# A change to a kernel

A Trainium2 kernel in raw Bass. Each change is traced through the code before it is run; then its result is given, and at the end why.

## The inputs

The reference program's inputs, by name, type and shape:

~~~text
L0_attn_x: float32 [4, 512, 256]
L0_attn_wq: float32 [256, 256]
L0_attn_bq: float32 [256]
L0_attn_wk: float32 [256, 256]
L0_attn_bk: float32 [256]
L0_attn_wv: float32 [256, 256]
L0_attn_bv: float32 [256]
L0_attn_wg: float32 [256, 256]
L0_attn_bg: float32 [256]
L0_attn_wo: float32 [256, 256]
L0_attn_bo: float32 [256]
L0_attn_gn_w: float32 [256]
L0_attn_gn_b: float32 [256]
L0_attn_gamma: float32 [16]
L0_ffn_gate_kernel: float32 [256, 8]
L0_ffn_w0_kernel: float32 [8, 256, 512]
L0_ffn_w1_kernel: float32 [8, 256, 512]
L0_ffn_wo_kernel: float32 [8, 512, 256]
L0_c: float32 [4, 256]
L0_wmod: float32 [256, 1536]
~~~

## The kernel

This version passes the check below. Parts that the changes do not touch are left out, as marked.

~~~python
from contextlib import ExitStack
import concourse.bass as bass
from concourse import mybir
F32 = mybir.dt.float32
I32 = mybir.dt.int32
U32 = mybir.dt.uint32
ALU = mybir.AluOpType
ACT = mybir.ActivationFunctionType
AX = mybir.AxisListType
P = 128
B, S, D = 4, 512, 256
H, DH = 16, 16
FT = D // P
HPT = H // FT
NC = S // P
NTOK = B * S
E, F = 8, 512
# ... lines 18 to 20 left out
COMB, TOK, BAT, ROW = D, D + E, D + E + 1, D + E + 2
META = ROW - D
REGION = NTOK + P
PAD_ROW = E * REGION
N_TILES = (NTOK * TOPK + E * (P - 1)) // P
EARLY = 10
# ... lines 27 to 35 stand in the diff
    def __init__(self, items, banks, full, drained, later=()):
        self.names = [n for n, _ in items]
        self.who = [w for _, w in items]
        self.banks, self.full, self.drained, self.later = banks, full, drained, later
    def round(self, b, name):
        return b + 1 if name in self.later else b
    def bank(self, name):
        return self.banks[self.names.index(name) % 2]
    def filled(self, b, name):
        return self.round(b, name) * len(self.names) + (self.names.index(name) + 1)
    def drains(self, b, name):
        return self.count(self.round(b, name), self.names.index(name))
    def count(self, r, i):
        w = self.who[i]
        return self.drained[w], r * self.who.count(w) + (CREDIT + self.who[:i + 1].count(w))
    def free(self, b, name):
        i, r = self.names.index(name), self.round(b, name)
        if i >= 2:
            return self.count(r, i - 2)
        w = self.who[i - 2]
        return self.drained[w], r * self.who.count(w) + (CREDIT - (1 - i))
def adaln_block(nc, x, wq, bq, wk, bk, wv, bv, wg, bg, wo, bo, gn_w, gn_b, gamma,
                gate_k, w0, w1, wo_e, c, wmod, out):
    ctx = ExitStack()
    with ctx:
        def sb(name, shape, dt=F32):
            return ctx.enter_context(nc.sbuf_tensor(name, shape, dt))
        def sem(name):
            return ctx.enter_context(nc.semaphore(name))
# ... lines 65 to 69 left out
        wq_s, wk_s, wv_s, wg_s, wo_s = (sb(n, [P, FT, D]) for n in ("wq_s", "wk_s", "wv_s", "wg_s", "wo_s"))
# ... lines 71 to 76 left out
        bv_bc, bo_bc = sb("bv_bc", [P, D]), sb("bo_bc", [P, D])
        gam_bc = sb("gam_bc", [P, H])
        ident, tri, ones, blk, blkavg = (sb(n, [P, P]) for n in ("ident", "tri", "ones", "blk", "blkavg"))
# ... lines 80 to 91 left out
        st1, mv1 = sb("st1", [P, B * NC, 6]), sb("mv1", [P, B * NC, 2])
        ve1, rs1 = sb("ve1", [P, B * NC]), sb("rs1", [P, B * NC])
        xn = sb("xn", [P, NC, D])
        hT = sb("hT", [P, FT, S])
        qT, kT, qd = sb("qT", [P, FT, S]), sb("kT", [P, FT, S]), sb("qd", [P, FT, S])
        qx = sb("qx", [P, FT, HPT * P])
        vx = sb("vx", [P, NC, 2 * D])
# ... lines 99 to 108 left out
        st2, mv2, ve2, rs2 = sb("st2", [P, NC, 6]), sb("mv2", [P, NC, 2]), sb("ve2", [P, NC]), sb("rs2", [P, NC])
        h2 = sb("h2", [P, NC, ROW])
        h2T = hT
# ... lines 112 to 116 left out
        lg, mx, ix = sb("lg", [P, NC, E]), sb("mx", [P, NC, 8]), sb("ix", [P, NC, 8], U32)
# ... lines 118 to 140 left out
        ps = [ctx.enter_context(nc.psum_tensor(f"ps{i}", [P, 512], F32)) for i in range(8)]
# ... lines 142 to 146 left out
        front = Ring(FRONT, [ps[4], ps[5]], sem("front_full"), {"act": sem("front_act"), "dve": sem("front_dve")})
        tail = Ring(TAIL, [ps[6], ps[7]], sem("tail_full"), {"act": sem("tail_act"), "dve": sem("tail_dve")},
                    LATER)
# ... lines 150 to 161 left out
        scored, masked, pv_done, state_up = sems("scored masked pv_done state_up")
# ... lines 163 to 175 left out
        N_FRONT_CHAIN, N_TAIL_CHAIN = 4, 45
# ... lines 177 to 183 left out
        def run_steps(eng, step, first=0):
# ... lines 185 to 189 left out
            with eng.Fori(0, loops) as j:
                loop_loads[0] = 2 * j
                for s in range(EARLY, EARLY + 4):
                    step(4 * j + s, s)
            for i in range(EARLY + 4 * loops, N_TILES + 2):
                step(i, i)
        def table(i):
            return tabi[0] if isinstance(i, int) and i < EARLY else tabi[1]
        def heads(ap, pairs):
            base = [list(d) for d in ap.ap]
            return bass.AP(ap.tensor, ap.offset, [base[0], [4 * DH, pairs], [3 * DH, 2], [1, DH]])
        x_v = x.rearrange("b (t p) d -> b p t d", p=P)
        out_v = out[0:NTOK, :].rearrange("(b t p) d -> b p t d", p=P, t=NC)
        wk_v = lambda w: w.rearrange("(k p) n -> p k n", p=P)
        col = lambda v: v.rearrange("(k p) -> p k", p=P)
# ... lines 205 to 212 stand in the diff
            for s, v in pairs:
                eng.wait_ge(s, v)
            eng.sem_inc(passed, 1)
# ... lines 216 to 221 left out
        def _(sp):
# ... lines 223 to 251 left out
            def store_x(b, done_sem):
                wait(sp, tail.drains(b, "wo23"))
# ... lines 254 to 287 left out
        def _(pool):
            g = nc.gpsimd
            for t, value in ((ident[:, :], 0.0), (tri[:, :], 1.0), (blk[:, :], 1.0), (hmask[:, :], 1.0),
                             (tmpl[:, :], 0.0)):
                last = g.memset(t, value)
# ... lines 293 to 306 left out
            g.affine_select(out=hmask[:, :], in_=hmask[:, :], compare_op=ALU.is_ge, fill=0.0, base=DH - 1,
                            pattern=[[DH, HPT]], channel_multiplier=-1).then_inc(const_ready, 1)
# ... lines 309 to 318 left out
            def expand_q(b, c):
                if c == 0:
                    wait(pool, front.drains(b, "q0"))
                pool.wait_ge(scored, grp(b, 4 + 4 * (c - 1) + 2))
                q = qT[:, 0, c * P:(c + 1) * P].unsqueeze(1).broadcast_to([P, HPT, P])
                m = hmask[:, :].unsqueeze(2).broadcast_to([P, HPT, P])
                g.tensor_tensor(qx[:, 0, :].rearrange("p (h n) -> p h n", h=HPT), q, m, ALU.mult).then_inc(qx_pool, 1)
            def group_power(b):
                wait(pool, tail.drains(b, "gn"))
                power(grs[:, :], gve[:, :], FT, grstd)
            def modulate(b):
# ... lines 330 to 336 left out
                g.tensor_tensor(hv, hv, gsc[:, bass.ds(b, 1), D:2 * D].broadcast_to([P, NC, D]),
                                ALU.add).then_inc(h2_ready, 1)
            def scatter(b, tiles):
                if 0 in tiles:
                    settle(pool, [(idx_ready, b + 1), (row_ready, b + 1)], pool_passed)
                for t in tiles:
                    for k in range(TOPK):
                        g.indirect_dma_start(routed, bass.IndirectOffsetOnAxis(ap=idx[:, k, t:t + 1], axis=0),
                                             h2[:, t, :], None).then_inc(scattered, 16)
            def scatter_done(b):
                pool.wait_ge(scattered, 16 * (TOPK * NC) * b + 16 * (TOPK * NC))
                pool.sem_inc(h2_free, 1)
# ... lines 349 to 351 left out
            pool.sem_inc(h2_free, 1)
            pool.wait_ge(const_ready, CONSTS)
            expand_q(0, 0)
            pool.wait_ge(var1, 2)
            power(rs1[:, NC:B * NC], ve1[:, NC:B * NC], (B - 1) * NC, rstd1)
            for c in range(1, NC):
                expand_q(0, c)
            pool.wait_ge(gsc_in, 16)
            with pool.Fori(0, B - 1) as b:
                group_power(b)
                expand_q(b + 1, 0)
# ... lines 363 to 371 stand in the diff
                g.indirect_dma_start(gbr[s % 2], None, gb_dram, bass.IndirectOffsetOnAxis(
                    ap=meta[s % 4][:, BAT - D:BAT - D + 1].bitcast(I32), axis=0)).then_inc(gbr_in[s % 2], 16)
            def add_rows(i, s, first=False, last=False):
                if not last:
                    fetch_gb(i + 1, s + 1)
                if not first:
                    pool.wait_ge(added, 16 * i)
                    pool.sem_inc(added_ok, 1)
                settle(pool, [(y_done, i + 3)], pool_passed)
                g.indirect_dma_start(out, bass.IndirectOffsetOnAxis(
                    ap=meta[s % 4][:, TOK - D:TOK - D + 1].bitcast(I32), axis=0), ey[s % 2], None,
                    compute_op=ALU.add).then_inc(added, 16)
            pool.sem_inc(added_ok, 4)
# ... lines 385 to 403 left out
        def _(act):
# ... lines 405 to 409 left out
            act.dma_start(bv_bc[:, :], bv.partition_broadcast(P)).then_inc(small_in, 16)
            act.dma_start(bo_bc[:, :], bo.partition_broadcast(P)).then_inc(small_in, 16)
            act.dma_start(gam_bc[:, :], gamma.partition_broadcast(P)).then_inc(small_in, 16)
            for ft in range(FT):
                act.dma_start(gcol[:, ft:ft + 1], gamma[ft * HPT:(ft + 1) * HPT].unsqueeze(1).unsqueeze(2)
                              .broadcast_to([HPT, DH, 1])).then_inc(small_in, 16)
            act.wait_ge(modT_ready, 2)
            def features(b):
                for ft in range(FT):
                    act.wait_ge(front.full, front.filled(b, f"hT{ft}"))
                    a.activation(hT[:, ft, :], front.bank(f"hT{ft}")[:, :], ACT.Identity,
                                 scale=ca1T[:, ft, bass.ds(b, 1)], bias=saT[:, ft, bass.ds(b, 1)])\
                        .then_inc(front.drained["act"], 1)
            def bias(b, n, dst, vec):
                for ft in range(FT):
                    act.wait_ge(front.full, front.filled(b, f"{n}{ft}"))
                    a.activation(dst[:, ft, :], front.bank(f"{n}{ft}")[:, :], ACT.Identity,
                                 bias=vec[:, ft:ft + 1]).then_inc(front.drained["act"], 1)
            def gate(b):
                for ft in range(FT):
                    act.wait_ge(front.full, front.filled(b, f"g{ft}"))
                    a.activation(z[:, ft, :], front.bank(f"g{ft}")[:, :], ACT.Identity,
                                 bias=bg_s[:, ft:ft + 1]).then_inc(z_ready, 1)
                    a.activation(th[:, ft, :], front.bank(f"g{ft}")[:, :], ACT.Tanh, scale=0.5,
                                 bias=bgh_s[:, ft:ft + 1]).then_inc(front.drained["act"], 1)
            def expand_q(b, c):
                if c == 0:
                    wait(act, front.drains(b, "q1"))
                act.wait_ge(scored, grp(b, 4 + 4 * (c - 1) + 4))
                for h in range(HPT):
                    a.activation(qx[:, 1, h * P:(h + 1) * P], qT[:, 1, c * P:(c + 1) * P], ACT.Copy,
                                 scale=hmask[:, h:h + 1]).then_inc(qx_act, 1)
# ... lines 442 to 444 left out
                    a.activation(ro[:, ft, :], ret[ft][:, :], ACT.Identity, scale=gA[:, ft:ft + 1],
                                 bias=gB[:, ft:ft + 1]).then_inc(ro_ready, 1)
# ... lines 447 to 453 stand in the diff
            act.sem_inc(tail.drained["act"], CREDIT + 2)
            act.sem_inc(front.drained["act"], CREDIT)
            act.sem_inc(ro_ready, 2)
# ... lines 457 to 461 left out
            act.wait_ge(bgh_ready, 1)
            gate(0)
# ... lines 464 to 471 stand in the diff
                group_normed(b)
                bias(b + 1, "k", kT, bk_s)
                gate(b + 1)
                expand_q(b + 1, 0)
# ... lines 476 to 483 stand in the diff
                act.wait_ge(it_full, i + 3)
                act.wait_ge(dn_full, i + 1)
                a.copy(eit[s % 2], ps[5][:, :].rearrange("p (k n) -> p k n", k=KF)).then_inc(it_act, 1)
# ... lines 487 to 490 left out
            def act_step(i, s):
                if not (isinstance(i, int) and not 0 <= i - 1 < N_TILES):
                    turn_back(i - 1, s - 1)
                if not (isinstance(i, int) and i >= N_TILES):
# ... lines 495 to 504 left out
        def _(dve):
            v = nc.vector
            class Chain:
# ... lines 508 to 511 left out
                def inc(self, ins):
                    ins.then_inc(self.s, 1)
                    self.k += 1
                def value(self):
                    return self.s, self.b * self.per + self.k
                def wait(self):
                    dve.wait_ge(*self.value())
# ... lines 519 to 521 left out
                def end(self):
                    assert self.k == self.per, (self.s, self.k)
            setup, ln1, fr, tl, tb = (Chain(setup_chain, 0), Chain(ln1_chain, 0), Chain(front_chain, N_FRONT_CHAIN),
# ... lines 525 to 527 left out
            v.memset(ones[:, :], 1.0).then_inc(dve_const, 1)
# ... lines 529 to 554 left out
            def normed(b):
                for t in range(NC):
                    v.tensor_scalar(xn[:, t, :], tile_of_x(NC * b + t), mv1[:, bass.ds(NC * b + t, 1), 0],
                                    rs1[:, bass.ds(NC * b + t, 1)], ALU.subtract, ALU.mult).then_inc(xn_ready, 1)
# ... lines 559 to 563 left out
            v.tensor_scalar(ca1T[:, :, :], modT[:, FT:2 * FT, :], 1.0, None, ALU.add).then_inc(modT_ready, 1)
# ... lines 565 to 576 left out
            v.tensor_copy(gve[:, :], ones[:, 0:FT]).then_inc(modrow_ready, 1)
# ... lines 578 to 593 left out
            setup.inc(v.tensor_copy(tile_f[:, :], tile_i[:, :]))
            setup.wait()
            dve.sem_inc(front.drained["dve"], CREDIT)
            dve.sem_inc(tail.drained["dve"], CREDIT)
            dve.sem_inc(masked, 2)
            dve.sem_inc(setup_done, 1)
            for b in range(1, B):
                dve.wait_ge(x_in[b], 16)
            norm_stats(ln1, NC, (B - 1) * NC, NC, st1, mv1, ve1, var1)
            def decay_q(b):
                for ft in range(FT):
                    wait(dve, front.drains(b, f"q{ft}"))
                    v.tensor_tensor(qd[:, ft, :].rearrange("p (c n) -> p c n", c=NC),
# ... lines 607 to 637 stand in the diff
                    if c == 1 and isinstance(b, int) and b == 0:
                        dve.sem_inc(tail.drained["dve"], 1)
                    dst = stt if c else state
                    v.tensor_tensor(dst[:, :, :], tail.bank(n)[:, 0:D].rearrange("p (k n) -> p k n", k=FT),
                                    blk[:, :].unsqueeze(1).broadcast_to([P, FT, P]),
                                    ALU.mult).then_inc(tail.drained["dve"], 1)
                    if c:
                        wait(dve, tail.drains(b, n))
                        if c > 1:
                            dve.wait_ge(state_up, 4 * b + 2)
                        for ft in range(FT):
                            v.scalar_tensor_tensor(out=state[:, ft, :], in0=state[:, ft, :],
                                                   scalar=qdec[:, ft, P:P + 1], in1=stt[:, ft, :],
                                                   op0=ALU.mult, op1=ALU.add).then_inc(state_up, 1)
                for g in range(4):
                    n = 4 * c + g
                    dve.wait_ge(scored, grp(b, n) + (4 + 1))
                    dve.wait_ge(pv_done, grp(b, n) + 1)
# ... lines 656 to 663 stand in the diff
                for ft in range(FT):
                    tl.inc(v.bn_stats(gst[:, ft, :], ret[ft][:, :]))
                settle(dve, [tl.value()], dve_passed)
                tl.inc(v.bn_aggr(gmv[:, 0, :], gst[:, 0, :]))
                v.bn_aggr(gmv[:, 1, :], gst[:, 1, :]).then_inc(gn_stat, 1)
                dve.wait_ge(gn_full, b + 1)
                gb_ = tail.bank("gn")
# ... lines 671 to 673 left out
                dve.wait_ge(tail.full, tail.filled(b, "gn"))
                v.scalar_tensor_tensor(out=gve[:, :], in0=gb_[:, 8:8 + FT], scalar=EPS, in1=gav[:, :, 1],
                                       op0=ALU.add, op1=ALU.add).then_inc(tail.drained["dve"], 1)
# ... lines 677 to 689 left out
            def attention_out(b):
                for n, t0 in (("wo01", 0), ("wo23", 2)):
                    dve.wait_ge(tail.full, tail.filled(b, n))
                    att = tail.bank(n)[:, :].rearrange("p (t d) -> p t d", t=2)
                    tl.link(v.tensor_tensor(att, att, bo_bc[:, :].unsqueeze(1).broadcast_to([P, 2, D]), ALU.add))
                    tl.link(v.tensor_tensor(att, att, gsc[:, bass.ds(b, 1), 0:D].broadcast_to([P, 2, D]), ALU.mult))
                    xv = xs[:, bass.ds(NC * b + t0, 2), :]
                    v.tensor_tensor(xv, xv, att, ALU.add).then_inc(tail.drained["dve"], 1)
            def second_stats(b):
                settle(dve, [tail.drains(b, "wo23")], dve_passed)
                norm_stats(tl, NC * b, NC, 0, st2, mv2, ve2, var2)
            def second_norm(b):
                dve.wait_ge(rstd2, b + 1)
                dve.wait_ge(h2_free, b + 1)
# ... lines 704 to 718 stand in the diff
                tl.link(v.tensor_copy(ixf[:, :, :], ix[:, :, 0:TOPK]))
                for k in range(TOPK):
                    tl.inc(v.tensor_tensor(oh[:, k, :, :], erow[:, :].unsqueeze(1).broadcast_to([P, NC, E]),
# ... lines 722 to 727 stand in the diff
                                     batid[:, bass.ds(NC * b, NC)]))
                dve.wait_ge(vt_ready, b + 1)
                for k, sg in ((0, 0.25), (1, -0.25)):
                    tl.inc(v.tensor_scalar(pk[:, k, :], vt[:, :], sg, 0.25, ALU.mult, ALU.add))
                tl.wait()
                for k in range(TOPK):
                    tl.inc(v.tensor_tensor(cmb[:, k, :, :], oh[:, k, :, :],
                                           pk[:, k, :].unsqueeze(2).broadcast_to([P, NC, E]), ALU.mult))
                tl.wait()
                v.tensor_tensor(h2[:, :, COMB:COMB + E], cmb[:, 0, :, :], cmb[:, 1, :, :],
# ... lines 738 to 749 stand in the diff
                    tl.inc(v.tensor_tensor(posk[:, k, :, :], oh[:, k, :, :], pos[:, :, :], ALU.mult))
                tl.wait()
                tl.link(v.tensor_reduce(posf[:, :, :], posk[:, :, :, :], AX.X, ALU.add))
# ... lines 753 to 779 stand in the diff
                    tb.link(v.tensor_tensor(padr[:, :], carry[0:1, 0, :], ebase[0:1, :], ALU.add))
                    v.tensor_copy(padi[:, :], padr[:, :]).then_inc(pad_ready, 1)
                else:
                    tb.link(v.memset(done[:, :], 0.0))
                    v.tensor_scalar(base0[:, :], ecol[:, :], float(REGION), float(-PAD_ROW), ALU.mult, ALU.add)\
                        .then_inc(pad_early, 1)
            def tiles_before(rnd):
                dve.wait_ge(table_pe, 3 * rnd + 1)
                tb.link(v.tensor_scalar(cnti[:, :], table_ps[0:E, 0:1], float(P - 1) * rnd, None, ALU.add))
                tb.link(v.tensor_scalar(cnti[:, :], cnti[:, :], 7, None, ALU.logical_shift_right))
                tb.link(v.tensor_copy(tlf[:, :], cnti[:, :]))
                v.tensor_tensor(tls[:, :], tlf[:, :], done[:, :], ALU.subtract).then_inc(tls_ready, 1)
            def tile_columns(rnd):
                dve.wait_ge(table_pe, 3 * rnd + 2)
                dve.wait_ge(tls_ready, 2 * rnd + 1)
                tb.link(v.tensor_scalar(stc[:, :], table_ps[0:E, 1:2], float(EARLY * rnd), None, ALU.add))
                tb.inc(v.tensor_tensor(enc[:, :], stc[:, :], tls[:, :], ALU.add))
                tb.link(v.scalar_tensor_tensor(out=bas[:, :], in0=stc[:, :], scalar=float(-P), in1=base0[:, :],
                                               op0=ALU.mult, op1=ALU.add))
                tb.inc(v.tensor_scalar(ge, tile_f[:, :], stc[:, 0:1], None, ALU.is_ge))
                tb.link(v.scalar_tensor_tensor(out=bas[:, :], in0=done[:, :], scalar=float(P), in1=bas[:, :],
                                               op0=ALU.mult, op1=ALU.add))
                tb.inc(v.scalar_tensor_tensor(out=ine, in0=tile_f[:, :], scalar=enc[:, 0:1], in1=ge,
                                              op0=ALU.is_lt, op1=ALU.mult))
                tb.link(v.tensor_scalar(row0, tile_f[:, :], float(P), bas[:, 0:1], ALU.mult, ALU.add))
                if not rnd:
                    tb.link(v.tensor_scalar(done[:, :], stc[:, :], -1.0, float(EARLY), ALU.mult, ALU.add))
                    tb.link(v.scalar_tensor_tensor(out=done[:, :], in0=done[:, :], scalar=0.0, in1=tls[:, :],
                                                   op0=ALU.max, op1=ALU.min))
                tb.link(v.tensor_tensor(tab[:, 0, :], row0, ine, ALU.mult))
                v.tensor_scalar(tab[:, 1, :], ine, ecol[:, 0:1], None, ALU.mult).then_inc(tls_ready, 1)
            def table_rows(rnd):
                dve.wait_ge(table_pe, 3 * rnd + 3)
                if rnd:
                    tb.link(v.tensor_copy(tabi[1][:, :, 0:EARLY], tabi[0][:, :, 0:EARLY]))
                lo, hi = (EARLY, N_TILES) if rnd else (0, EARLY)
                v.tensor_scalar(tabi[rnd][:, 0, lo:hi], table_ps[0:1, 128 + lo:128 + hi], float(PAD_ROW), None,
                                ALU.add).then_inc(tab_ready, 1)
                v.tensor_copy(tabi[rnd][:, 1, lo:hi], table_ps[0:1, 128 + N_TILES + lo:128 + N_TILES + hi])\
                    .then_inc(tab_ready, 1)
                dve.wait_ge(tab_ready, 2 * rnd + 2)
            def take_rows(i, s):
                dve.wait_ge(rt_full, i + 1)
                v.tensor_copy(rT[s % 2], ps[4][:, 0:D].rearrange("p (k n) -> p k n", k=FT)).then_inc(rt_dve, 1)
                dve.wait_ge(added_ok, i + 1)
                v.tensor_copy(meta[s % 4][:, :].bitcast(I32), rows[s % 2][:, D:ROW].bitcast(I32)).then_inc(row_used, 1)
            def silu_mul(i, s):
                dve.wait_ge(th_done, i + 1)
                v.scalar_tensor_tensor(out=eth[s % 2], in0=eth[s % 2], scalar=1.0, in1=up_ps[s % 2][0][:, :],
                                       op0=ALU.add, op1=ALU.mult).then_inc(in_done, 1)
# ... lines 830 to 842 left out
            def dve_step(i, s):
                const = isinstance(i, int)
# ... lines 845 to 852 left out
            b = B - 1
            dve.sem_inc(row_used, 2)
# ... lines 855 to 863 stand in the diff
            silu_mul(0, 0)
            hidden(0, 0)
            attention_out(b)
            wait(dve, tail.drains(b, "wo23"))
            dve.sem_inc(tail.drained["dve"], 1)
            silu_mul(1, 1)
            take_rows(2, 2)
            second_stats(b)
            second_norm(b)
# ... lines 873 to 882 stand in the diff
                elif i == 6:
                    tile_columns(1)
                elif i == 7:
                    table_rows(1)
            run_steps(dve, dve_step, first=8)
        @block.tensor
        def _(pe):
            mm, tr = nc.tensor.matmul, nc.tensor.transpose
            pe.wait_ge(silu_ready, 1)
            pe.wait_ge(const_ready, CONSTS)
            for k in range(FT):
                last = tr(ps[4][:, k * B:(k + 1) * B], c_t[:, k * P:(k + 1) * P], ident[0:B, 0:B])
            last.then_inc(setup_pe, 1)
            pe.wait_ge(silu_ready, 2)
            pe.wait_ge(wmod_in, 16)
            for m in range(2 * FT):
                for k in range(FT):
                    last = mm(ps[5][:, m * B:(m + 1) * B], wmod_s[:, k, m * P:(m + 1) * P], siluT[:, k, :],
                              start=k == 0, stop=k == FT - 1)
            last.then_inc(setup_pe, 1)
            for m in range(2):
                for k in range(FT):
                    last = mm(ps[2 + m][0:B, :], siluT[:, k, :], wmod_s[:, k, 512 * (m + 1):512 * (m + 2)],
                              start=k == 0, stop=k == FT - 1)
            last.then_inc(setup_pe, 1)
            pe.sem_inc(scored, 4)
            pe.sem_inc(pv_done, 4)
            pe.wait_ge(modT_ready, 2)
            def turn_x(b):
                for ft in range(FT):
                    n = f"hT{ft}"
                    if ft == 0:
                        pe.wait_ge(xn_ready, NC * b + NC)
                    wait(pe, front.free(b, n))
                    for t in range(NC):
                        last = tr(front.bank(n)[:, t * P:(t + 1) * P], xn[:, t, ft * P:(ft + 1) * P], ident[:, :])
                    last.then_inc(front.full, 1)
            def project(b, w, s, tiles=range(FT)):
                for ft in tiles:
                    n = f"{w}{ft}"
                    wait(pe, front.free(b, n))
                    for k in range(FT):
# ... lines 925 to 938 stand in the diff
                    for c in range(m):
                        for ft in range(FT):
# ... lines 941 to 952 stand in the diff
                        if isinstance(b, int) and b == 0:
# ... lines 954 to 959 stand in the diff
                if c < NC - 1:
                    n = f"st{c}"
                    wait(pe, tail.free(b, n))
                    for ft in range(FT):
# ... lines 964 to 969 stand in the diff
                        pe.wait_ge(qx_pool, NC * b + (c + 1))
                    elif g == 2:
                        pe.wait_ge(qx_act, NC * HPT * b + HPT * (c + 1))
                    pe.wait_ge(masked, grp(b, n) + 1)
                    mm(sc[n % 2][:, :], kT[:, ft, cs], qx[:, ft, (g % 2) * 512:(g % 2 + 1) * 512],
                       start=True, stop=True).then_inc(scored, 1)
                if between is not None:
                    between()
                for g in range(4):
                    n, ft = 4 * c + g, g // 2
                    pe.wait_ge(masked, grp(b, n) + (1 + 2))
                    for i in range(4):
                        j, q = (4 * (g % 2) + i) // 2, i % 2
                        at = ft * D + j * 4 * DH + q * 2 * DH
                        last = mm(ret[ft][32 * j:32 * j + 32, cs], vx[:, c, at:at + 2 * DH],
                                  sm[:, g, i * P:(i + 1) * P], start=c == 0 and q == 0, stop=q == 1,
                                  skip_group_check=True)
                    last.then_inc(pv_done, 1)
            def average(b):
                pe.wait_ge(gn_stat, b + 1)
                wait(pe, tail.free(b, "gn"))
                mm(tail.bank("gn")[:, 0:2 * FT], blkavg[:, :], gmv[:, :, :].rearrange("p k m -> p (k m)"),
                   start=True, stop=True).then_inc(gn_full, 1)
            def average_dev(b):
                pe.wait_ge(gn_dev, b + 1)
                mm(tail.bank("gn")[:, 8:8 + FT], blkavg[:, :], gd2[:, :], start=True, stop=True)\
                    .then_inc(tail.full, 1)
            def out_rows(b):
                pe.wait_ge(prod_ready, 2 * b + 2)
                for n, t0 in (("wo01", 0), ("wo23", 2)):
                    wait(pe, tail.free(b, n))
                    for t in range(2):
                        for k in range(FT):
                            last = mm(tail.bank(n)[:, t * D:(t + 1) * D], ro[:, k, (t0 + t) * P:(t0 + t + 1) * P],
                                      wo_s[:, k, :], start=k == 0, stop=k == FT - 1)
                    last.then_inc(tail.full, 1)
            def turn_h2(b):
                pe.wait_ge(h2_ready, b + 1)
                for ft in range(FT):
                    n = f"h2T{ft}"
                    wait(pe, tail.free(b, n))
# ... lines 1011 to 1062 stand in the diff
                else:
                    pe.wait_ge(pad_early, 1)
                mm(table_ps[0:E, 0:1], carry[:, 0, :], ident[:, 0:1], start=True, stop=True).then_inc(table_pe, 1)
            def firsts(rnd):
                pe.wait_ge(tls_ready, 2 * rnd + 1)
                mm(table_ps[0:E, 1:2], tri[0:E, 0:E], tls[:, :], start=True, stop=True).then_inc(table_pe, 1)
            def fold(rnd):
                pe.wait_ge(tls_ready, 2 * rnd + 2)
                mm(table_ps[0:1, 128:128 + 2 * N_TILES], ones[0:E, 0:1], tab[:, :, :].rearrange("e a n -> e (a n)"),
# ... lines 1072 to 1074 left out
            def turn_rows(i, s):
# ... lines 1076 to 1078 left out
                for k in range(FT):
                    last = tr(ps[4][:, k * P:(k + 1) * P], rows[s % 2][:, k * P:(k + 1) * P], ident[:, :])
                last.then_inc(rt_full, 1)
            def up(i, s, e, which, done):
                for k in range(FT):
                    last = mm(up_ps[s % 2][which][:, :], rT[s % 2][:, k, :],
                              weights(e, (which * FT + k) * F, F), start=k == 0, stop=k == FT - 1)
                last.then_inc(done, 1)
            def turn_hidden(i, s):
                pe.wait_ge(in_done, 2 * i + 6)
                pe.wait_ge(it_act, i + 1)
                for k in range(KF):
                    last = tr(ps[5][:, k * P:(k + 1) * P], ein[s % 2][:, k * P:(k + 1) * P], ident[:, :])
                last.then_inc(it_full, 1)
            def down(i, s):
# ... lines 1094 to 1096 left out
                for k in range(KF):
                    last = mm(down_ps, eit[s % 2][:, k, :], weights(e, 2 * FT * F + k * D, D),
                              start=k == 0, stop=k == KF - 1)
                last.then_inc(dn_full, 1)
            def pe_step(i, s, between=None, before_down=None):
                const = isinstance(i, int)
                here = not (const and i >= N_TILES)
                before = not (const and not 0 <= i - 1 < N_TILES)
# ... lines 1105 to 1109 left out
                if between is not None:
                    between()
                if before:
# ... lines 1113 to 1117 left out
                if before_down is not None:
                    before_down()
                if before:
# ... lines 1121 to 1129 stand in the diff
            pe.sem_inc(dn_full, 2)
            average(b)
            average_dev(b)
# ... lines 1133 to 1135 left out
            def out_drained():
                wait(pe, tail.drains(b, "wo23"))
                pe.sem_inc(tail.full, 1)
            pe_step(1, 1, before_down=out_drained)
            pe_step(2, 2)
            turn_h2(b)
# ... lines 1142 to 1148 stand in the diff
            pe_step(6, 6, between=lambda: firsts(1))
            pe_step(7, 7, between=lambda: fold(1))
            run_steps(pe, pe_step, first=8)
# ... lines 1152 to 1169 left out
~~~

## The check

Each version is built for the chip and then run in the instruction-level simulator with its race detector on. The run must end, and the outputs must be finite and agree with the reference within bounds. A version can fail by a data race, a semaphore race, a deadlock, NaN or inf, wrong values, a read of memory that it has not written, or a refusal by the build. The simulator fills memory that was never written with NaN and refuses most reads of bytes that still belong to an earlier tile. The race detector takes semaphore waits and drains, with what follows from them, as order. Queue order serves between TensorE's matmuls and transposes, except in the row-tile case below; on another engine it does not order a compute instruction's write after an earlier compute instruction's read, whatever the distance. It also counts as data races, when nothing orders them, two engines on one PSUM bank and 32-partition quadrant, reads included; two matmuls from different row tiles of one tiling mode into one bank and quadrant; and two Pool instructions in which different Q7 cores both read or both write the same 16 partitions, the cores being counted from each operand's start partition. A wait on an engine's compute instruction covers its earlier compute instructions. Most reads of SBUF or PSUM bytes last written under another tensor's name are refused, padding included.

## Change 1, to the kernel above

~~~diff
--- before.py
+++ after.py
@@ -27,9 +27,9 @@
 assert EARLY <= ((B - 1) * S * TOPK - E * (P - 1)) // P
 WE = FT * F * 2 + KF * D
 FRONT = [("hT0", "act"), ("hT1", "act"), ("q0", "act"), ("q1", "act"), ("k0", "act"), ("k1", "act"),
-         ("g0", "act"), ("g1", "act"), ("v01", "dve"), ("v23", "dve"), ("kd01", "dve"), ("kd2", "dve")]
-TAIL = [("st0", "dve"), ("h2T0", "act"), ("h2T1", "act"), ("logits", "dve"), ("st1", "dve"), ("rank", "dve"),
-        ("st2", "dve"), ("gn", "dve"), ("wo01", "dve"), ("wo23", "dve")]
+         ("kd01", "dve"), ("kd2", "dve"), ("g0", "act"), ("g1", "act"), ("v01", "dve"), ("v23", "dve")]
+TAIL = [("st0", "dve"), ("h2T0", "act"), ("h2T1", "act"), ("logits", "dve"), ("st1", "dve"), ("st2", "dve"),
+        ("rank", "dve"), ("gn", "dve"), ("wo01", "dve"), ("wo23", "dve")]
 LATER = ("h2T0", "h2T1", "logits", "rank")
 CREDIT = 2
 class Ring:
@@ -205,8 +205,8 @@
         wmod_v = wk_v(wmod)
         we_v = [(0, w0, FT, F), (FT * F, w1, FT, F), (2 * FT * F, wo_e, KF, D)]
         w0e = lambda e, k: we[:, e, k * F:(k + 1) * F]
-        def h2T_bank(b, ft):
-            return ps[7] if isinstance(b, int) and b == B - 1 else tail.bank(f"h2T{ft}")
+        def tail_bank(b, name):
+            return ps[7] if isinstance(b, int) and b == B - 1 and name in LATER else tail.bank(name)
         def wait(eng, pair):
             eng.wait_ge(pair[0], pair[1])
         def settle(eng, pairs, passed):
@@ -363,9 +363,8 @@
                 modulate(b)
                 expand_q(b + 1, 1)
                 expand_q(b + 1, 2)
-                scatter(b, (0,))
                 expand_q(b + 1, 3)
-                scatter(b, (1, 2, 3))
+                scatter(b, range(NC))
                 scatter_done(b)
             def fetch_gb(i, s):
                 settle(pool, [(row_used, i + 3), (y_done, i + 1)], pool_passed)
@@ -447,7 +446,7 @@
             def h2_features(b):
                 for ft in range(FT):
                     act.wait_ge(tail.full, tail.filled(b, f"h2T{ft}"))
-                    a.copy(h2T[:, ft, :], h2T_bank(b, ft)[:, :]).then_inc(tail.drained["act"], 1)
+                    a.copy(h2T[:, ft, :], tail_bank(b, f"h2T{ft}")[:, :]).then_inc(tail.drained["act"], 1)
             def top_tanh(b):
                 act.wait_ge(vd_ready, b + 1)
                 a.activation(vt[:, :], vd[:, :], ACT.Tanh, scale=0.5).then_inc(vt_ready, 1)
@@ -464,8 +463,8 @@
             act.wait_ge(const_ready, CONSTS)
             expand_q(0, 0)
             expand_q(0, 1)
+            expand_q(0, 2)
             with act.Fori(0, B - 1) as b:
-                expand_q(b, 2)
                 expand_q(b, 3)
                 features(b + 1)
                 bias(b + 1, "q", qT, bq_s)
@@ -476,8 +475,8 @@
                 expand_q(b + 1, 1)
                 h2_features(b)
                 top_tanh(b)
+                expand_q(b + 1, 2)
             b = B - 1
-            expand_q(b, 2)
             expand_q(b, 3)
             act.sem_inc(it_act, 1)
             def turn_back(i, s):
@@ -607,31 +606,31 @@
                                     qT[:, ft, :].rearrange("p (c n) -> p c n", c=NC),
                                     qdec[:, ft, 0:P].unsqueeze(1).broadcast_to([P, NC, P]),
                                     ALU.mult).then_inc(qd_ready, 1)
-            def gates_and_rows(b):
+            def gates(b):
                 fr.start(b)
                 for ft in range(FT):
                     wait(dve, front.drains(b, f"g{ft}"))
                     zv = z[:, ft, :]
                     fr.inc(v.scalar_tensor_tensor(out=zv, in0=th[:, ft, :], scalar=1.0, in1=zv,
                                                   op0=ALU.add, op1=ALU.mult))
-                for n, t0 in (("v01", 0), ("v23", 2)):
-                    dve.wait_ge(front.full, front.filled(b, n))
-                    for t in range(2):
-                        ins = v.tensor_tensor(heads(vx[:, t0 + t, :], H // 2),
-                                              front.bank(n)[:, t * D:(t + 1) * D].rearrange("p (j q d) -> p j q d", q=2, d=DH),
-                                              bv_bc[:, :].rearrange("p (j q d) -> p j q d", q=2, d=DH), ALU.add)
-                        if t:
-                            ins.then_inc(front.drained["dve"], 1)
-                        else:
-                            fr.inc(ins)
+            def rows_v(b, n, t0):
+                dve.wait_ge(front.full, front.filled(b, n))
+                for t in range(2):
+                    ins = v.tensor_tensor(heads(vx[:, t0 + t, :], H // 2),
+                                          front.bank(n)[:, t * D:(t + 1) * D].rearrange("p (j q d) -> p j q d", q=2, d=DH),
+                                          bv_bc[:, :].rearrange("p (j q d) -> p j q d", q=2, d=DH), ALU.add)
+                    if t:
+                        ins.then_inc(front.drained["dve"], 1)
+                    else:
+                        fr.inc(ins)
+            def rows_k(b):
                 for n, c0, m in (("kd01", 0, 2), ("kd2", 2, 1)):
                     dve.wait_ge(front.full, front.filled(b, n))
                     v.tensor_tensor(kd[:, c0:c0 + m, :].rearrange("p c (h d) -> p c h d", d=DH),
                                     front.bank(n)[:, 0:m * D].rearrange("p (c h d) -> p c h d", c=m, d=DH),
                                     kdec[:, :].unsqueeze(1).unsqueeze(3).broadcast_to([P, m, H, DH]),
                                     ALU.mult).then_inc(front.drained["dve"], 1)
-                fr.end()
-            def chunk_dve(b, c, between=None):
+            def chunk_dve(b, c, between={}):
                 if c < NC - 1:
                     n = f"st{c}"
                     dve.wait_ge(tail.full, tail.filled(b, n))
@@ -656,8 +655,8 @@
                     v.tensor_tensor(sm[:, g, :], sc[n % 2][:, :],
                                     dmask[:, 4 * g:4 * g + 4, :].rearrange("p h n -> p (h n)"),
                                     ALU.mult).then_inc(masked, 1)
-                    if g == 1 and between is not None:
-                        between()
+                    for step in between.get(g, ()):
+                        step()
             def group_norm(b, between=None):
                 tl.start(b)
                 settle(dve, [(pv_done, grp(b, 4 * NC) + 4)], dve_passed)
@@ -704,15 +703,16 @@
                 for t in range(NC):
                     v.tensor_scalar(h2[:, t, 0:D], tile_of_x(NC * b + t), mv2[:, t, 0:1], rs2[:, t:t + 1],
                                     ALU.subtract, ALU.mult).then_inc(h2n_ready, 1)
-            def choose(b):
+            def choose_top(b):
                 dve.wait_ge(tail.full, tail.filled(b, "logits"))
-                v.tensor_copy(lg[:, :, :], tail.bank("logits")[:, 0:NC * E].rearrange("p (t e) -> p t e", e=E))\
+                v.tensor_copy(lg[:, :, :], tail_bank(b, "logits")[:, 0:NC * E].rearrange("p (t e) -> p t e", e=E))\
                     .then_inc(tail.drained["dve"], 1)
                 settle(dve, [tail.drains(b, "logits")], dve_passed)
                 for t in range(NC):
                     tl.inc(v.max(mx[:, t, :], lg[:, t, :]))
                 tl.wait()
                 v.tensor_tensor(vd[:, :], mx[:, :, 0], mx[:, :, 1], ALU.subtract).then_inc(vd_ready, 1)
+            def choose_places(b):
                 for t in range(NC):
                     tl.inc(v.max_index(ix[:, t, :], mx[:, t, :], lg[:, t, :]))
                 tl.wait()
@@ -722,6 +722,7 @@
                                            ixf[:, :, k:k + 1].broadcast_to([P, NC, E]), ALU.is_equal))
                 tl.wait()
                 v.tensor_tensor(msk[:, :, :], oh[:, 0, :, :], oh[:, 1, :, :], ALU.add).then_inc(msk_ready, 1)
+            def choose_weights(b):
                 tl.inc(v.tensor_copy(h2[:, :, TOK:TOK + 1].rearrange("p t a -> p (t a)").bitcast(I32),
                                      tokid[:, bass.ds(NC * b, NC)]))
                 tl.inc(v.tensor_copy(h2[:, :, BAT:BAT + 1].rearrange("p t a -> p (t a)").bitcast(I32),
@@ -738,12 +739,13 @@
                                 ALU.add).then_inc(row_ready, 1)
             def places(b):
                 dve.wait_ge(tail.full, tail.filled(b, "rank"))
-                rk = tail.bank("rank")
+                rk = tail_bank(b, "rank")
                 for t in range(NC):
                     tl.link(v.tensor_tensor(carry[:, t + 1, :], carry[:, t, :],
                                             rk[:, 64 + E * t:64 + E * t + E], ALU.add))
                 v.tensor_tensor(pos[:, :, :], rk[:, 0:NC * E].rearrange("p (t e) -> p t e", e=E),
                                 carry[:, 0:NC, :], ALU.add).then_inc(tail.drained["dve"], 1)
+            def rows_of_tokens(b):
                 wait(dve, tail.drains(b, "rank"))
                 tl.link(v.tensor_tensor(pos[:, :, :], pos[:, :, :], ebase[:, :].unsqueeze(1).broadcast_to([P, NC, E]), ALU.add))
                 for k in range(TOPK):
@@ -753,27 +755,44 @@
                 v.tensor_copy(idx[:, :, :], posf[:, :, :]).then_inc(idx_ready, 1)
                 tl.link(v.tensor_copy(carry[:, 0, :], carry[:, NC, :]))
                 tl.end()
+            def normed_next(b):
+                dve.wait_ge(state_up, 4 * (b - 1) + 4)
+                normed(b)
+            def chunks_0_to_2(b, before=None):
+                if before is None:
+                    for c in range(3):
+                        chunk_dve(b, c)
+                    return
+                chunk_dve(b, 0)
+                chunk_dve(b, 1, {1: [lambda: choose_top(before)],
+                                 3: [lambda: choose_places(before)]})
+                chunk_dve(b, 2, {0: [lambda: places(before)], 2: [lambda: choose_weights(before)],
+                                 3: [lambda: rows_of_tokens(before)]})
             decay_q(0)
-            gates_and_rows(0)
-            chunk_dve(0, 0)
-            chunk_dve(0, 1)
+            rows_k(0)
+            gates(0)
+            rows_v(0, "v01", 0)
+            rows_v(0, "v23", 2)
+            fr.end()
+            chunks_0_to_2(0)
             dve.sem_inc(tail.drained["dve"], 1)
             dve.wait_ge(rstd1, 2)
             dve.wait_ge(gsc_in, 16)
             with dve.Fori(0, B - 1) as b:
-                chunk_dve(b, 2)
-                chunk_dve(b, 3, between=lambda: normed(b + 1))
+                normed_next(b + 1)
+                chunk_dve(b, 3)
                 group_norm(b)
                 decay_q(b + 1)
                 gated(b)
                 attention_out(b)
+                rows_k(b + 1)
                 second_stats(b)
-                gates_and_rows(b + 1)
+                gates(b + 1)
+                rows_v(b + 1, "v01", 0)
                 second_norm(b)
-                chunk_dve(b + 1, 0)
-                choose(b)
-                chunk_dve(b + 1, 1)
-                places(b)
+                rows_v(b + 1, "v23", 2)
+                fr.end()
+                chunks_0_to_2(b + 1, b)
             tb.start(0)
             def tiles_of_experts(rnd):
                 if rnd:
@@ -855,9 +874,8 @@
             dve.sem_inc(in_done, 4)
             dve.sem_inc(y_done, 2)
             tiles_of_experts(0)
-            chunk_dve(b, 2, between=lambda: tiles_before(0))
-            tile_columns(0)
-            chunk_dve(b, 3, between=lambda: table_rows(0))
+            chunk_dve(b, 3, {0: [lambda: tiles_before(0)], 2: [lambda: tile_columns(0)]})
+            table_rows(0)
             group_norm(b, between=lambda: take_rows(0, 0))
             take_rows(1, 1)
             gated(b)
@@ -873,10 +891,13 @@
             for i in range(2, 8):
                 dve_step(i, i)
                 if i == 3:
-                    choose(b)
-                    dve.sem_inc(tail.drained["dve"], 1)
+                    choose_top(b)
+                    choose_places(b)
+                    choose_weights(b)
+                    dve.sem_inc(tail.drained["dve"], 2)
                 elif i == 4:
                     places(b)
+                    rows_of_tokens(b)
                     tiles_of_experts(1)
                 elif i == 5:
                     tiles_before(1)
@@ -925,14 +946,7 @@
                         last = mm(front.bank(n)[:, :], s[:, k, ft * P:(ft + 1) * P], hT[:, k, :],
                                   start=k == 0, stop=k == FT - 1)
                     last.then_inc(front.full, 1)
-            def rows_v_k(b):
-                for n, t0 in (("v01", 0), ("v23", 2)):
-                    wait(pe, front.free(b, n))
-                    for t in range(2):
-                        for k in range(FT):
-                            last = mm(front.bank(n)[:, t * D:(t + 1) * D], hT[:, k, (t0 + t) * P:(t0 + t + 1) * P],
-                                      wv_s[:, k, :], start=k == 0, stop=k == FT - 1)
-                    last.then_inc(front.full, 1)
+            def rows_k(b):
                 wait(pe, front.drains(b, "k1"))
                 for n, c0, m in (("kd01", 0, 2), ("kd2", 2, 1)):
                     wait(pe, front.free(b, n))
@@ -941,12 +955,20 @@
                             last = tr(front.bank(n)[:, c * D + ft * P:c * D + (ft + 1) * P],
                                       kT[:, ft, (c0 + c) * P:(c0 + c + 1) * P], ident[:, :])
                     last.then_inc(front.full, 1)
-            def chunk_pe(b, c, between=None):
+            def rows_v(b):
+                for n, t0 in (("v01", 0), ("v23", 2)):
+                    wait(pe, front.free(b, n))
+                    for t in range(2):
+                        for k in range(FT):
+                            last = mm(front.bank(n)[:, t * D:(t + 1) * D], hT[:, k, (t0 + t) * P:(t0 + t + 1) * P],
+                                      wv_s[:, k, :], start=k == 0, stop=k == FT - 1)
+                    last.then_inc(front.full, 1)
+            def chunk_pe(b, c, between=None, before_scores=None):
                 cs = slice(c * P, (c + 1) * P)
                 if c == 0:
                     pe.wait_ge(ro_ready, 2 * b + 2)
                     pe.wait_ge(qd_ready, 2 * b + 2)
-                    wait(pe, front.drains(b, "kd2"))
+                    wait(pe, front.drains(b, "v01"))
                 else:
                     if c == 1:
                         wait(pe, tail.drains(b, "st0"))
@@ -954,6 +976,8 @@
                             pe.sem_inc(tail.full, 3)
                     else:
                         pe.wait_ge(state_up, 4 * b + 2 * (c - 1))
+                    if c == 2:
+                        wait(pe, front.drains(b, "v23"))
                     for ft in range(FT):
                         mm(ret[ft][:, cs], state[:, ft, :], qd[:, ft, cs], start=True, stop=False,
                            skip_group_check=True)
@@ -964,6 +988,8 @@
                         last = mm(tail.bank(n)[:, ft * P:(ft + 1) * P], kd[:, c, ft * P:(ft + 1) * P],
                                   heads(vx[:, c, ft * D:(ft + 1) * D], HPT // 2), start=True, stop=True)
                     last.then_inc(tail.full, 1)
+                if before_scores is not None:
+                    before_scores()
                 for g in range(4):
                     n, ft = 4 * c + g, g // 2
                     if g == 0:
@@ -1011,52 +1037,53 @@
                     if isinstance(b, int) and b == B - 1 and ft:
                         wait(pe, tail.drains(b, "h2T0"))
                     for t in range(NC):
-                        last = tr(h2T_bank(b, ft)[:, t * P:(t + 1) * P], h2[:, t, ft * P:(ft + 1) * P], ident[:, :])
+                        last = tr(tail_bank(b, f"h2T{ft}")[:, t * P:(t + 1) * P], h2[:, t, ft * P:(ft + 1) * P], ident[:, :])
                     last.then_inc(tail.full, 1)
             def router(b):
                 wait(pe, tail.free(b, "logits"))
                 wait(pe, tail.drains(b, "h2T1"))
                 for t in range(NC):
                     for k in range(FT):
-                        last = mm(tail.bank("logits")[:, t * E:(t + 1) * E], h2T[:, k, t * P:(t + 1) * P],
+                        last = mm(tail_bank(b, "logits")[:, t * E:(t + 1) * E], h2T[:, k, t * P:(t + 1) * P],
                                   gate_s[:, k, :], start=k == 0, stop=k == FT - 1)
                 last.then_inc(tail.full, 1)
             def rank(b):
                 wait(pe, tail.free(b, "rank"))
                 pe.wait_ge(msk_ready, b + 1)
                 mv = msk[:, :, :].rearrange("p t e -> p (t e)")
-                mm(tail.bank("rank")[:, 0:NC * E], tri[:, :], mv, start=True, stop=True)
-                mm(tail.bank("rank")[:, 64:64 + NC * E], ones[:, :], mv, start=True, stop=True).then_inc(tail.full, 1)
+                mm(tail_bank(b, "rank")[:, 0:NC * E], tri[:, :], mv, start=True, stop=True)
+                mm(tail_bank(b, "rank")[:, 64:64 + NC * E], ones[:, :], mv, start=True, stop=True).then_inc(tail.full, 1)
             turn_x(0)
             wait(pe, front.drains(0, "hT1"))
             pe.wait_ge(w_in, 16 * 4)
-            for w, s in (("q", wq_s), ("k", wk_s), ("g", wg_s)):
-                project(0, w, s)
-            rows_v_k(0)
+            project(0, "q", wq_s)
+            project(0, "k", wk_s)
+            rows_k(0)
+            project(0, "g", wg_s)
+            rows_v(0)
             pe.wait_ge(setup_done, 1)
-            chunk_pe(0, 0)
-            chunk_pe(0, 1)
-            wait(pe, tail.drains(0, "st1"))
+            for c in range(3):
+                chunk_pe(0, c)
+            wait(pe, tail.drains(0, "st2"))
             pe.sem_inc(tail.full, 1)
             pe.wait_ge(wo_in, 16 * 2)
             with pe.Fori(0, B - 1) as b:
-                chunk_pe(b, 2)
-                chunk_pe(b, 3)
-                turn_x(b + 1)
+                chunk_pe(b, 3, between=lambda: turn_x(b + 1))
+                wait(pe, front.drains(b + 1, "hT1"))
+                project(b + 1, "q", wq_s, [0])
                 average(b)
-                wait(pe, front.drains(b + 1, "hT1"))
-                project(b + 1, "q", wq_s)
+                project(b + 1, "q", wq_s, [1])
                 average_dev(b)
-                project(b + 1, "k", wk_s, [0])
+                project(b + 1, "k", wk_s)
                 out_rows(b)
-                project(b + 1, "k", wk_s, [1])
+                rows_k(b + 1)
                 project(b + 1, "g", wg_s)
-                rows_v_k(b + 1)
+                rows_v(b + 1)
                 chunk_pe(b + 1, 0)
                 turn_h2(b)
                 router(b)
                 chunk_pe(b + 1, 1)
-                rank(b)
+                chunk_pe(b + 1, 2, before_scores=lambda: rank(b))
             def counts(rnd):
                 if rnd:
                     pe.wait_ge(pad_ready, 1)
@@ -1121,9 +1148,8 @@
                     down(i - 1, s - 1)
             b = B - 1
             counts(0)
-            chunk_pe(b, 2, between=lambda: firsts(0))
+            chunk_pe(b, 3, between=lambda: firsts(0))
             fold(0)
-            chunk_pe(b, 3)
             pe.wait_ge(tab_ready, 2)
             pe.wait_ge(we_in, 16 * 3 * E)
             pe.sem_inc(it_full, 2)
@@ -1142,7 +1168,7 @@
             pe_step(3, 3, between=lambda: router(b))
             def last_rank():
                 wait(pe, tail.drains(b, "logits"))
-                pe.sem_inc(tail.full, 1)
+                pe.sem_inc(tail.full, 2)
                 rank(b)
             pe_step(4, 4, between=last_rank)
             pe_step(5, 5, between=lambda: counts(1))
~~~

### Trace

1. Hunks in order.
 - FRONT: `kd01`, `kd2` move ahead of `g0`.
 - TAIL: `st2` moves ahead of `rank`, so `st2` is index 5 (`ps[7]`) and `rank` index 6 (`ps[6]`).
 - `h2T_bank` becomes `tail_bank`: `ps[7]` for LATER names at constant b = 3.
 - Pool loop: one `scatter(b, range(NC))` after `expand_q(b + 1, 3)`.
 - ACT: `h2_features` uses `tail_bank`; `expand_q(·, 2)` moves to the prologue and the end of the loop.
 - DVE: `gates_and_rows` splits into `gates`, `rows_v`, `rows_k`; `chunk_dve` takes a dict of steps per g; `choose` splits in three and `places` in two; loop reordered, chunks 0 to 2 of b+1 in trip b; the final tail is reordered and credits 2.
 - PE: `rows_k` and `rows_v` split; chunk 0 waits on `v01`, chunk 2 on `v23`; `before_scores` added; prologue, loop and final part reordered.

2. Front ring. PE fills hT, q, k, kd01, kd2, g, v01, v23, which is the new list order. DVE drains kd01, kd2, v01, v23: `rows_k`, `gates`, `rows_v`, `rows_v`. Round r ends at 4r+6 with credit 2. `front.free(b, "hT0")` uses who[-2] = `v01`: 4r+1, and at r=1 that is 5, the value after round 0's v01 (2+3). The counts agree.

3. Does `kd` have an unordered overwrite? `rows_k(b+1)` writes `kd` on DVE after `attention_out(b)`. The last PE reader by the name `kd` is st2(b), and `dve.wait_ge(tail.full, tail.filled(b, n))` for st2 came earlier on DVE; `turn_x(b + 1)` later reads the same bytes as `xn`, and `rows_k(b + 1)` first waits for `front.full` at kd01, which PE fills after `turn_x(b + 1)`. Together these waits order it.

4. Does `vx` chunk 3 arrive before its reader? `front.drains(b, "v23")` is taken at c == 2, whose st2 reads `vx[:, 2]`. Chunks 0 and 1 read t = 0, 1, written under `v01`, awaited at c == 0. `rows_v(b+1)` overwrites `vx` only after `group_norm(b)` settled `pv_done`, so the old PV reads are done.

5. `xn`: `normed_next(b+1)` waits for `state_up` at 4b+4, reached by chunk 2 of b; `rstd1` is waited before the loop. PE transposes in chunk 3 `between`, waiting for `xn_ready` at 4(b+1)+4, and DVE issues `normed_next` before chunk 3, so no cycle arises there.

6. Tail ring, PE side. Order per round: st0, h2T0, h2T1, logits, st1, st2, rank, gn, wo01, wo23. PE runs chunk 0 (st0), `turn_h2`, `router`, chunk 1 (st1), chunk 2 with st2, then `before_scores` doing rank, then gn, wo01, wo23 in the next trip. This matches. Prologue fills: st0=1, `sem_inc(tail.full, 3)`=4, st1=5, st2=6, `sem_inc` 1 = 7, gn=8, wo01=9, wo23=10. The filler increment for rank is preceded by `wait(pe, tail.drains(0, "st2"))`.

7. Tail ring, DVE drains. Names drained by dve: st0, logits, st1, st2, rank, gn, wo01, wo23, eight a round, credit 2.
 - Round 0: credit 2; st0 = 3; `dve.sem_inc(tail.drained["dve"], 1)` at c == 1, b == 0 stands for logits = 4; st1 = 5; the wait `tail.drains(0, "st1")` is 0·8 + 2 + 3 = 5, met.
 - st2 = 6, its wait is 6, met. The increment after `chunks_0_to_2(0)` stands for rank = 7. gn = 8, wo01 = 9, wo23 = 10.
 Round 0 closes.

8. Loop trip b = 0, the call `chunks_0_to_2(1, 0)`. `chunk_dve(1, 0)` drains st0: 11. It has c = 0, so no self-wait. Next is `chunk_dve(1, 1, {1: [choose_top], 3: [choose_places]})`. Is logits drained before st1 is waited for?
 - It waits for `tail.full` at filled(1, "st1") = 10+5 = 15. PE reaches this: `router(0)` brings 14, and st1's free asks for h2T1 on act at 2+4 = 6, given by ACT's `h2_features(0)` (4 at the start, plus two). So 15 comes.
 - The `b == 0` increment does not apply; b here is the loop expression plus 1.
 - `v.tensor_tensor(dst..., tail.bank(n)...)...then_inc(tail.drained["dve"], 1)` brings 12.
 - `if c: wait(dve, tail.drains(b, n))` needs count(1, 4) = 8 + 2 + 3 = 13, because `who[:5]` holds st0, logits, st1.
 - The only increment left that could bring 13 is the logits copy in `choose_top(0)`, which now sits at `between.get(1)`, behind this wait on the same DVE queue.

9. Can another engine supply the missing increment? The ring's dve semaphore is raised in the printed lines only by DVE: st drains, the gn `scalar_tensor_tensor`, `attention_out`, logits copy, `places`, and explicit `dve.sem_inc`. Lines 671-673 and 677-689 are left out, but the eight-per-round arithmetic of the old list, where `choose(b)` ran before `chunk_dve(b + 1, 1)`, leaves no spare increment. In that old order st0 = 11, logits = 12, st1 = 13, exactly the wait. So the shortage of one is real.

10. What the others do: PE goes on to the chunk 1 scores and stops at `masked`, and chunk 2 needs `state_up`, both from DVE. ACT has done `h2_features(0)` and stops in `top_tanh(0)` on `vd_ready`. Pool waits for `scored`. Nothing reaches DVE.

11. Remaining places. st2 then rank is consistent: chunk 2 drains st2 before `places`. ACT's `expand_q(b + 1, 2)` after `top_tanh` is itself in a feasible order. The end part gives `sem_inc(tail.full, 2)` and `sem_inc(tail.drained["dve"], 2)` for st1 and st2 of the nonexistent round 4, which fits the new list. In `last_rank` the PE waits for the logits drain first.

12. Weighing: steps 2 to 6 show no earlier race in the changed orders. Step 8 is certain on every schedule, in the first loop trip: DVE waits for 13 with the semaphore at 12 and holds the only increment behind the wait. The forecast is a deadlock.

Verdict before the run: it deadlocks (chance of passing: 3 in 100).

### Result

The version deadlocked.

~~~text
DeadlockException: Deadlock detected!
simulate(): machine quiescent with 13 timeline(s) still parked — deadlock:
  Core 0: DVE waits for an instruction of its own.
  The program has branches, so an instruction said to be still to come may never run.
  Core 0: DVE is stuck at I-1765 (TensorScalarPtr, kernel.py:648): tail_dve (Sem105) is 12 and must be >= 13. DVE I-1577 (TensorScalarPtr, kernel.py:674) adds 1 on each pass of its loop, and DVE is stuck in that loop at I-1765; 14 more instructions would add to it.
  Core 0: SP is stuck at I-4682 (FusedRegOps, just before kernel.py:254): tail_dve (Sem105) is 12 and must be >= 18. DVE I-1577 (TensorScalarPtr, kernel.py:674) adds 1 on each pass of its loop, and DVE is stuck in that loop at I-1765; 14 more instructions would add to it.
  Core 0: PL is stuck at I-607 (TensorTensor, kernel.py:325): scored (Sem143) is 26 and must be >= 30. PE I-2790 (Matmult, kernel.py:1000) adds 1 on each pass of its loop, and PE is stuck in that loo
~~~

## Trying a fix

Step 8 found it: `tail_dve` is 12 where the DVE's own st1 wait at kernel.py:648 needs 13, and the logits copy in `choose_top` stands behind that wait. The repair must drain logits between st0 and st1, the order of `TAIL` and of the PE.

~~~diff
--- before.py
+++ after.py
@@ -764,7 +764,6 @@
                         chunk_dve(b, c)
                     return
-                chunk_dve(b, 0)
-                chunk_dve(b, 1, {1: [lambda: choose_top(before)],
-                                 3: [lambda: choose_places(before)]})
+                chunk_dve(b, 0, {3: [lambda: choose_top(before)]})
+                chunk_dve(b, 1, {3: [lambda: choose_places(before)]})
                 chunk_dve(b, 2, {0: [lambda: places(before)], 2: [lambda: choose_weights(before)],
                                  3: [lambda: rows_of_tokens(before)]})
~~~

The copy now follows chunk 0's last mask, so st0, logits and st1 bring 11, 12 and 13. The PE can finish chunk 0, `turn_h2` and `router` without chunk 1's masks, so no new cycle appears. The settle on logits and the free counts for st2 and rank then name the right drains. The remaining risk is a race in the reordered loop or last round that the deadlock hid; the printed counts there agree, so a pass is likely. Chance of passing: 81 in 100.

The patched version passed the check.

The pass confirms the cause and the forecast that no race was hidden behind the deadlock; the patched version was not run on a chip. The patch cures the fault. It gives up one interleaving: the rest of `choose_top` now also stands before chunk 1's state update and its first two masks, though only the logits copy had to. The last round credits `st1` and `st2` after its logits copy, so no second place needed mending.

## Why change 1 failed

`tail.drained["dve"]` is one counter, and `count` turns a name's place in `TAIL` into a threshold. A threshold stands for the named drain and those listed before it only while DVE issues them all ahead of the later ones. Before the change, `choose(b)` before `chunk_dve(b + 1, 1)` kept that order.

The rule comes from the code's arithmetic. A chip would hang as well: the Trainium skill's page on debugging hangs lists unsatisfiable semaphore waits as a cause (chip not run).

The trace in hindsight. The forecast was right, and for the real cause. Step 8 decided it, and the message bears out its arithmetic. Recounted, these numbers hold: round 0 ends at 10, the `st1` fill is 15, and the ACT threshold is 6. Step 10's Pool wait on `scored` is in the message too.

Step 9 leaned on lines left out, using the old order's 11, 12, 13 to exclude a spare increment; the result settles that. The patched version keeps the orders of steps 3 to 6 and 11, and it passed.

To carry over. When drains that share one counting semaphore are moved or interleaved, list the increments in the new issue order beside the order that the thresholds assume, then check that each self-wait on that queue has enough increments that do not stand behind it, and that each wait on another queue still counts the drain it names.
